# A change to a kernel

A Trainium2 kernel in raw Bass. Each change is traced through the code before it is run; then its result is given, and at the end why.

## The inputs

From the reference program:

~~~python
kernel_name = 'mk_seq_postln_d2_jaxref_r8_18b9cc'
~~~

The reference program's inputs, by name, type and shape:

~~~text
L0_attn_x: float32 [4, 1024, 128]
L0_attn_Mq: float32 [128, 512]
L0_attn_Mk: float32 [128, 512]
L0_attn_Mv: float32 [128, 128]
L0_ffn_q_w: float32 [128, 128]
L0_ffn_q_b: float32 [128]
L0_ffn_k_w: float32 [128, 64]
L0_ffn_k_b: float32 [64]
L0_ffn_v_w: float32 [128, 64]
L0_ffn_v_b: float32 [64]
L0_ffn_o_w: float32 [128, 128]
L0_ffn_o_b: float32 [128]
L0_ffn_router_w: float32 [128, 8]
L0_ffn_router_b: float32 [8]
L0_ffn_w1: float32 [8, 128, 256]
L0_ffn_b1: float32 [8, 256]
L0_ffn_w2: float32 [8, 256, 128]
L0_ffn_b2: float32 [8, 128]
L1_attn_W1: float32 [128, 128]
L1_attn_conv_w: float32 [128, 1, 3]
L1_attn_conv_b: float32 [128]
L1_attn_A: float32 [256]
L1_attn_Wb: float32 [256, 128]
L1_attn_bb: float32 [256]
L1_attn_Wc: float32 [128, 256]
L1_attn_bc: float32 [128]
L1_attn_Wd: float32 [128, 128]
L1_attn_bd: float32 [128]
L1_attn_Wdelta: float32 [256, 128]
L1_attn_bdelta: float32 [256]
L1_attn_W2: float32 [128, 128]
L1_attn_Wlast: float32 [128, 128]
L1_ffn_gate_w: float32 [8, 128]
L1_ffn_gate_b: float32 [8]
L1_ffn_w1: float32 [8, 512, 128]
L1_ffn_b1: float32 [8, 512]
L1_ffn_w2: float32 [8, 128, 512]
L1_ffn_b2: float32 [8, 128]
~~~

## The kernel

This version passes the check below. Parts that the changes do not touch are left out, as marked.

~~~python
from contextlib import ExitStack
import concourse.bass as bass
import numpy as np
from concourse import mybir
F32 = mybir.dt.float32
F32R = mybir.dt.float32r
ACT = mybir.ActivationFunctionType
ALU = mybir.AluOpType
AX = mybir.AxisListType.X
ds = bass.ds
D = 128
B, S = 4, 1024
N = B * S
TILE = 128
TILES = N // TILE
PAD = TILE
TAIL = S
BANK = 512
G = 8
EPS = 1e-5
E = 8
class Core:
    def __init__(self, nc, stack):
        self.nc, self.stack, self.sems = nc, stack, []
    def sb(self, name, shape, dt=F32, stack=None):
        return (stack or self.stack).enter_context(self.nc.sbuf_tensor(name, shape, dt))
    def ps(self, name, shape, stack):
        return stack.enter_context(self.nc.psum_tensor(name, shape, F32))
    def sem(self, name):
        self.sems.append(self.nc.alloc_semaphore(name=name))
        return self.sems[-1]
# ... lines 32 to 37 left out
    sem = core.sem(f"{name}_loaded")
# ... lines 39 to 44 left out
def layer_norm_stage(core, name, src, dst, mean_w, loads=()):
    nc = core.nc
    CH = N // BANK
    CREDIT = 2
    with ExitStack() as st:
        squared = core.sb(f"{name}_squared", [D, 2, BANK], stack=st)
        log_var = core.sb(f"{name}_log_var", [D, 2, BANK], stack=st)
        inverse = core.sb(f"{name}_inverse", [D, 2, BANK], stack=st)
        eps = core.sb(f"{name}_eps", [D, 1], stack=st)
        mean = core.ps(f"{name}_mean", [D, 2, BANK], st)
        var = core.ps(f"{name}_var", [D, 2, BANK], st)
        mean_done = core.sem(f"{name}_mean_done")
        centred_done = core.sem(f"{name}_centred_done")
        squared_done = core.sem(f"{name}_squared_done")
        var_done = core.sem(f"{name}_var_done")
        log_done = core.sem(f"{name}_log_done")
        inverse_done = core.sem(f"{name}_inverse_done")
        eps_set = core.sem(f"{name}_eps_set")
        normed = core.sem(f"{name}_normed")
        turn = core.sem(f"{name}_turn")
# ... lines 65 to 71 left out
        def tokens(c):
            return ds(c * BANK, BANK)
# ... lines 74 to 82 left out
                def means(c):
                    for p in range(2):
                        pe.wait_ge(centred_done, CREDIT + c + p - 1)
                        nc.tensor.matmul(mean[:, p, :], mean_w, src[:, tokens(c + p)],
                                         start=True, stop=True).then_inc(mean_done, 1)
                def variances(c):
                    for p in range(2):
                        pe.wait_ge(squared_done, c + p + 1)
                        pe.wait_ge(log_done, CREDIT + c + p - 1)
                        nc.tensor.matmul(var[:, p, :], mean_w, squared[:, p, :],
                                         start=True, stop=True).then_inc(var_done, 1)
# ... lines 94 to 97 left out
                def centre(c):
                    for p in range(2):
                        dve.wait_ge(mean_done, c + p + 1)
                        nc.vector.tensor_tensor(dst[:, tokens(c + p)], src[:, tokens(c + p)], mean[:, p, :],
                                                ALU.subtract).then_inc(centred_done, 1)
                def scale(c):
                    for p in range(2):
                        dve.wait_ge(inverse_done, CREDIT + c + p + 1)
                        dve.wait_ge(squared_done, c + p + 1)
                        dve.wait_ge(centred_done, CREDIT + c + p + 1)
                        nc.vector.tensor_tensor(dst[:, tokens(c + p)], dst[:, tokens(c + p)], inverse[:, p, :],
                                                ALU.mult).then_inc(normed, 1)
# ... lines 110 to 115 left out
                def square(c):
                    for p in range(2):
                        act.wait_ge(centred_done, CREDIT + c + p + 1)
                        act.wait_ge(var_done, CREDIT + c + p - 1)
                        act.sem_inc(turn, 1)
                        nc.scalar.activation(squared[:, p, :], dst[:, tokens(c + p)],
                                             ACT.Square).then_inc(squared_done, 1)
                def invert(c):
                    for p in range(2):
                        act.wait_ge(var_done, CREDIT + c + p + 1)
                        act.wait_ge(inverse_done, CREDIT + c + p - 1)
                        nc.scalar.activation(log_var[:, p, :], var[:, p, :], ACT.Ln, bias=eps[:, :]).then_inc(log_done, 1)
                    for p in range(2):
                        act.wait_ge(log_done, CREDIT + c + p + 1)
                        act.wait_ge(normed, CREDIT + c + p - 1)
                        nc.scalar.activation(inverse[:, p, :], log_var[:, p, :], ACT.Exp,
                                             scale=-0.5).then_inc(inverse_done, 1)
# ... lines 133 to 137 left out
def values_stage(core, name, xT, w_v, values, width, dve_work):
    nc = core.nc
    PER = BANK // D
# ... lines 141 to 143 left out
        copied = core.sem(f"{name}_copied")
# ... lines 145 to 178 left out
        scaled = core.sb("a_scaled", [D, G, G // 2, 96], F32, st)
# ... lines 180 to 218 left out
                def tokens(head):
                    return ds(PAD + head * TILE, TILE) if not isinstance(head, int) else slice(PAD + head * TILE, PAD + (head + 1) * TILE)
# ... lines 221 to 347 left out
KPH = 4
# ... lines 349 to 389 left out
    CH = N // BANK
    PROJECT_AT = 4
    with ExitStack() as st:
        squared = core.sb("ln0_squared", [D, 2, BANK], F32, st)
        log_var = core.sb("ln0_log_var", [D, 2, BANK], F32, st)
        inverse = core.sb("ln0_inverse", [D, 2, BANK], F32, st)
        eps = core.sb("ln0_eps", [D, 1], F32, st)
        mean = core.ps("ln0_mean", [D, 2, BANK], st)
        var = core.ps("ln0_var", [D, 2, BANK], st)
# ... lines 399 to 401 left out
        mean_done = core.sem("ln0_mean_done")
        centred = core.sem("ln0_centred")
        squared_done = core.sem("ln0_squared_done")
        var_done = core.sem("ln0_var_done")
        log_done = core.sem("ln0_log_done")
        inverse_done = core.sem("ln0_inverse_done")
        normed = core.sem("ln0_normed")
# ... lines 409 to 415 left out
        def tokens(c):
            return slice(c * BANK, (c + 1) * BANK)
# ... lines 418 to 469 left out
                def square(c):
                    act.wait_ge(centred, c + 1)
                    if c >= 2:
                        act.wait_ge(var_done, c - 1)
                    nc.scalar.activation(squared[:, c % 2, :], dst[:, tokens(c)], ACT.Square).then_inc(squared_done, 1)
                def invert(c):
                    act.wait_ge(var_done, c + 1)
                    if c >= 2:
                        act.wait_ge(inverse_done, c - 1)
                    nc.scalar.activation(log_var[:, c % 2, :], var[:, c % 2, :], ACT.Ln, bias=eps[:, :]).then_inc(log_done, 1)
                    act.wait_ge(log_done, c + 1)
                    if c >= 2:
                        act.wait_ge(normed, c - 1)
                    nc.scalar.activation(inverse[:, c % 2, :], log_var[:, c % 2, :], ACT.Exp,
                                         scale=-0.5).then_inc(inverse_done, 1)
# ... lines 485 to 510 left out
                def centre(c):
                    dve.wait_ge(mean_done, c + 1)
                    nc.vector.tensor_tensor(dst[:, tokens(c)], src[:, tokens(c)], mean[:, c % 2, :],
                                            ALU.subtract).then_inc(centred, 1)
                def scale(c):
                    dve.wait_ge(inverse_done, c + 1)
                    dve.wait_ge(squared_done, c + 1)
                    dve.wait_ge(centred, c + 1)
                    nc.vector.tensor_tensor(dst[:, tokens(c)], dst[:, tokens(c)], inverse[:, c % 2, :],
                                            ALU.mult).then_inc(normed, 1)
# ... lines 521 to 541 left out
    items, pair, at = [], 0, 0
    n = number % BLOCKS_OF
    first = n % GROUPS == 0
    last = first and number > 0
# ... lines 546 to 579 left out
        self.nc, self.tiles, self.step, self.done = core.nc, tiles, core.sem(f"{name}_step"), 0
        self.p, self.left, self.cand, self.first, self.second = (
            room[:, n * tiles * E:(n + 1) * tiles * E].rearrange("p (t e) -> p t e", e=E) for n in range(self.WIDE))
        at = self.WIDE * tiles * E
# ... lines 584 to 588 left out
    def then(self, instruction):
        self.done += 1
        instruction.then_inc(self.step, 1)
        self.dve.wait_ge(self.step, self.done)
    def wide(self, a):
        return a.unsqueeze(2).broadcast_to([TILE, self.tiles, E])
    def row(self, a):
        return a.unsqueeze(1).broadcast_to([TILE, self.tiles, E])
# ... lines 597 to 618 left out
        self.then(self.nc.vector.scalar_tensor_tensor(out=self.left, in0=self.first, scalar=-4.0,
                                                      in1=self.p, op0=ALU.mult, op1=ALU.add))
# ... lines 621 to 630 left out
def second_attention_stage(core, xT, tiles, ident, bias_out, mla, router, logits, weights, iota, gate, gate_dram,
                           x_first, loads):
    nc = core.nc
    SLOTS = 4
# ... lines 635 to 637 left out
    with ExitStack() as st:
# ... lines 639 to 647 left out
        sums = core.sb("m_sums", [D, 2, BANK], F32, st)
        divisors = core.sb("m_divisors", [D, BANK], F32, st)
        log_sum = core.sb("m_log_sum", [D, BANK], F32, st)
        inverse = core.sb("m_inverse", [D, BANK], F32, st)
# ... lines 652 to 667 left out
        log_done = core.sem("m_log_done")
        inverse_done = core.sem("m_inverse_done")
        ao_done = core.sem("m_ao_done")
        turn = core.sem("m_turn")
# ... lines 672 to 674 left out
        to_exp = core.sem("m_to_exp")
        best = BestTwo(core, values[:, :, :].rearrange("p t f -> p (t f)"), EARLY, "m_best")
        ahead = plain[0:E, :, :].rearrange("p a n -> p (a n)")
        exped = core.sem("m_exped")
# ... lines 679 to 708 left out
        with nc.Block() as block:
# ... lines 710 to 818 left out
            def _(act):
# ... lines 820 to 824 left out
                def plain_copy(batch, half, bank):
                    act.wait_ge(split_done, 2 * batch - 2 + half + 1)
                    nc.scalar.activation(plain[:, half, :], ring[:, bank, :], ACT.Identity,
                                         bias=w_group[:, D:D + 1]).then_inc(ring_taken, 1)
# ... lines 829 to 1037 left out
def experts_stage(core, x_in, w1, b1, w2, b2, gate, ident, gates, rows, gate_dram, x_first, x_parts, blocks, residual, scale,
# ... lines 1039 to 1041 left out
    CH = N // BANK
# ... lines 1043 to 1047 left out
    with ExitStack() as st:
# ... lines 1049 to 1058 left out
        to_exp = core.sem("e_to_exp")
        exped = core.sem("e_exped")
# ... lines 1061 to 1072 left out
        turned = core.sem("e_turned")
# ... lines 1074 to 1081 left out
        with nc.Block() as block:
# ... lines 1083 to 1142 left out
            def _(act):
                def gelu(n):
                    c, u, e, f = place(n)
                    act.wait_ge(up_done, n + 1)
                    nc.scalar.activation(up[:, n % R, :], up[:, n % R, :], ACT.Gelu,
                                         bias=b1[:, e * blocks + f:e * blocks + f + 1]).then_inc(act_done, 1)
# ... lines 1149 to 1225 left out
CONV_W, CONV_B, A_COL, BB_COL, BDELTA_COL, BC_COL, BD_COL, VECS = 0, 3, 4, 6, 8, 10, 11, 12
W1_AT, WDELTA_AT, WB_AT, WC_AT, WD_AT, W2_AT, WLAST_AT, BLOCKS = 0, 1, 3, 5, 7, 8, 9, 10
LOG1P = (2.0, 0.66666322, 0.40024595, 0.27965158, 0.28157778)
def convolution_stage(core, x, w, vecs, xa):
    nc = core.nc
    with ExitStack() as st:
        ps = core.ps("c_ps", [D, 2, 2, BANK], st)
        x1 = core.sb("c_x1", [D, 2, S + 2], F32, st)
        left = core.sb("c_left", [D, 2, S], F32, st)
        both = core.sb("c_both", [D, 2, S], F32, st)
# ... lines 1236 to 1243 left out
        with nc.Block() as block:
# ... lines 1245 to 1253 left out
            def silu(act, b):
                act.wait_ge(conv_done, b + 1)
                nc.scalar.activation(xa[:, b * S:(b + 1) * S], conv[:, b % 2, :], ACT.Silu,
                                     bias=vecs[:, CONV_B:CONV_B + 1]).then_inc(xa_done, 1)
# ... lines 1258 to 1290 left out
def step_size_stage(core, xa, w, vecs, a_bar, b_bar):
    nc = core.nc
    CH = N // BANK
    with ExitStack() as st:
# ... lines 1295 to 1298 left out
        size, u, positive, inverse, z, z2, delta = (
# ... lines 1300 to 1308 left out
        log_done = core.sem("d_log_done")
        inverse_done = core.sem("d_inverse_done")
# ... lines 1311 to 1318 left out
        with nc.Block() as block:
# ... lines 1320 to 1334 left out
            def _(act):
# ... lines 1336 to 1340 left out
                def inverses(c):
                    for q in range(4):
                        act.wait_ge(raw_done, 2 * c + q + 1)
                        act.wait_ge(u_done, 2 * c + q + 1)
                        nc.scalar.activation(size[:, q, :], raw[:, q, :], ACT.Abs,
                                             bias=bdelta(q)).then_inc(size_done, 1)
# ... lines 1347 to 1354 left out
                    for q in range(4):
                        act.wait_ge(log_done, 2 * c + q + 1)
                        nc.scalar.activation(inverse[:, q, :], inverse[:, q, :], ACT.Exp,
                                             scale=-1.0).then_inc(inverse_done, 1)
                def positives(c):
                    for q in range(4):
                        act.wait_ge(delta_done, 2 * c + q + 1)
                        nc.scalar.activation(positive[:, q, :], raw[:, q, :], ACT.Relu,
                                             bias=bdelta(q)).then_inc(positive_done, 1)
                def squares(c):
                    for q in range(4):
                        act.wait_ge(z_done, 2 * c + q + 5)
                        act.wait_ge(poly_done, 2 * P * (c + 2) - 3 + q)
                        nc.scalar.activation(z2[:, q, :], z[:, q, :], ACT.Square).then_inc(z2_done, 1)
                def a_bars(c):
                    for q in range(4):
                        act.wait_ge(delta_done, 2 * c + q + 5)
                        act.sem_inc(act_turn, 1)
                        nc.scalar.activation(a_bar[:, q % 2, ds(c * BANK + q // 2 * BANK, BANK)], delta[:, q, :],
                                             ACT.Exp, scale=vecs[:, A_COL + q % 2:A_COL + q % 2 + 1]).then_inc(a_done, 1)
# ... lines 1375 to 1384 left out
            def _(dve):
# ... lines 1386 to 1388 left out
                dve.sem_inc(inverse_done, 4)
# ... lines 1390 to 1392 left out
                with dve.Fori(0, CH - 1, 2) as c:
                    for k in reversed(range(P)):
                        done = P - 1 - k
                        for q in range(4):
                            if done == 0:
# ... lines 1398 to 1400 left out
                                nc.vector.tensor_scalar(poly[k % 2][:, q, :], z2[:, q, :], LOG1P[k], None,
                                                        ALU.mult).then_inc(poly_done, 1)
                            else:
# ... lines 1404 to 1406 left out
                                nc.vector.scalar_tensor_tensor(out=poly[k % 2][:, q, :], in0=poly[(k + 1) % 2][:, q, :],
                                                               scalar=LOG1P[k],
                                                               in1=(z2 if k else z)[:, q, :],
                                                               op0=ALU.add, op1=ALU.mult).then_inc(poly_done, 1)
# ... lines 1411 to 1417 left out
                    for q in range(4):
                        dve.wait_ge(delta_done, 2 * c + q + 5)
                        dve.wait_ge(raw_b_done, 2 * c + q + 5)
                        nc.vector.scalar_tensor_tensor(out=b_bar[:, q % 2, ds(c * BANK + q // 2 * BANK, BANK)], in0=raw_b[:, q, :],
                                                       scalar=vecs[:, BB_COL + q % 2:BB_COL + q % 2 + 1], in1=delta[:, q, :],
                                                       op0=ALU.add, op1=ALU.mult).then_inc(b_done, 1)
            @block.gpsimd
            def _(pool):
                with pool.Fori(0, CH - 1, 2) as c:
                    for q in range(4):
                        pool.wait_ge(inverse_done, 2 * c + q + 5)
                        pool.wait_ge(poly_done, 2 * P * (c + 2) - 3 + q)
                        pool.wait_ge(z2_done, 2 * c + q + 1)
                        nc.gpsimd.tensor_tensor(z[:, q, :], u[:, q, :], inverse[:, q, :], ALU.mult).then_inc(z_done, 1)
def state_output_stage(core, x, xa, a_bar, b_bar, w, vecs, y):
    nc = core.nc
    with ExitStack() as st:
# ... lines 1435 to 1442 left out
        bias = core.sb("o_bias", [D, 1], F32, st)
# ... lines 1444 to 1453 left out
        turn = core.sem("o_turn")
# ... lines 1455 to 1457 left out
        with nc.Block() as block:
# ... lines 1459 to 1500 left out
            def _(dve):
# ... lines 1502 to 1511 left out
                def gate(b):
                    for h in range(2):
                        dve.wait_ge(res_done, CREDIT + 2 * b + h + 1)
                        dve.wait_ge(y_done, 2 * b + h + 1)
                        nc.vector.tensor_tensor(z[:, h, :], out[:, half_of(b, h)], res[:, h, :],
                                                ALU.mult).then_inc(z_done, 1)
# ... lines 1518 to 1539 left out
            def _(pool):
                def add_x(b):
                    for h in range(2):
                        pool.wait_ge(out_done, CREDIT + 2 * b + h + 1)
                        pool.wait_ge(y_done, 2 * b + h + 1)
                        pool.sem_inc(turn, 1)
                        nc.gpsimd.tensor_tensor(x_out[:, h, :], x[:, half_of(b, h)], out[:, half_of(b, h)],
                                                ALU.add).then_inc(x_out_done, 1)
                with pool.Fori(0, B) as b:
                    add_x(b)
SORT_TILES = (N + E * (TILE - 1)) // TILE + 1
SORT_TILES += -SORT_TILES % 4
TABLE = SORT_TILES + 2
PER = BANK // D
REGION = N + TILE
UNUSED = 8
RECORD = D + 8
# ... lines 1557 to 1582 stand in the diff
            return core.sb(f"p_{label}", shape, dt, st)
        x, p, left, cand = tmp("x"), tmp("p"), tmp("left"), tmp("cand")
        first, second, gate, chosen = tmp("first"), tmp("second"), tmp("gate"), tmp("chosen")
        m0, total, inv, m1, m2, r, place = (tmp(n, [TILE, PER_BATCH]) for n in (
            "m0", "total", "inv", "m1", "m2", "r", "place"))
        slots = tmp("slots", [TILE, TILES], U32)
        counts, upto, earlier = (tmp(n, [TILE, E, PER_BATCH]) for n in ("counts", "upto", "earlier"))
        start, count, padded, end, step_rows, ones = (tmp(n, [TILE, E]) for n in (
            "start", "count", "padded", "end", "step_rows", "ones"))
        over = tmp("over", [TILE, E, TILES])
        passed, moved = tmp("passed", [TILE, TABLE, E]), tmp("moved", [TILE, TABLE, E])
        expert, base = tmp("expert", [TILE, TABLE]), tmp("base", [TILE, TABLE])
# ... lines 1595 to 1609 stand in the diff
        chosen_done = core.sem("p_chosen_done")
        ranks_done = core.sem("p_ranks_done")
        slots_done = core.sem("p_slots_done")
        step = core.sem("p_step")
        recorded = core.sem("p_recorded")
        blank_zero = core.sem("p_blank_zero")
        blank_set = core.sem("p_blank_set")
# ... lines 1617 to 1626 stand in the diff
            @block.sync
            def _(sp):
                sp.dma_start(order[:, :], loads[0]).then_inc(order_in, 16)
                for to, at in loads[1:]:
                    sp.dma_start(to, at).then_inc(loaded, 16)
                sp.wait_ge(blank_set, 1)
                last = E * REGION + (SORT_TILES - UNUSED) * TILE
                sp.dma_start(scratch[last:last + UNUSED * TILE, :].rearrange("(t p) d -> p t d", p=TILE),
                             blank[:, E:, :]).then_inc(padded_done, 16)
                sp.wait_ge(pads_known, 1)
                for e in range(E):
                    at = sp.value_load(pad_at[0:1, e:e + 1], min_val=0, max_val=E * REGION)
                    sp.dma_start(scratch[ds(at, TILE), :], blank[:, e, :]).then_inc(padded_done, 16)
                sp.wait_ge(padded_done, 16 * (E + 1))
# ... lines 1641 to 1716 stand in the diff
                def then(instruction):
                    done[0] += 1
                    instruction.then_inc(step, 1)
                    dve.wait_ge(step, done[0])
                def reduce(out, a, op):
# ... lines 1722 to 1736 stand in the diff
                    reduce(r[:, :], cand[:, :, :], ALU.max)
# ... lines 1738 to 1746 stand in the diff
                    dve.sem_inc(to_exp, 1)
                    dve.wait_ge(exped, b + 1)
                    reduce(total[:, :], p[:, :, :], ALU.add)
                    then(nc.vector.reciprocal(inv[:, :], total[:, :]))
                    tt(p[:, :, :], p[:, :, :], wide(inv), ALU.mult)
                    reduce(m1[:, :], p[:, :, :], ALU.max)
                    pick_first(first, p, m1)
                    then(nc.vector.scalar_tensor_tensor(out=left[:, :, :], in0=first[:, :, :], scalar=-4.0,
                                                        in1=p[:, :, :], op0=ALU.mult, op1=ALU.add))
                    reduce(m2[:, :], left[:, :, :], ALU.max)
                    pick_first(second, left, m2)
                    tt(first[:, :, :], first[:, :, :], second[:, :, :], ALU.add)
                    tt(gate[:, :, :], p[:, :, :], first[:, :, :], ALU.mult)
                    then(nc.vector.tensor_scalar(first[:, :, :], gate[:, :, :], 0.0, None, ALU.is_gt))
                    tt(second[:, :, :], first[:, :, :], row(iota[:, 0:E]), ALU.mult)
                    reduce(r[:, :], second[:, :, :], ALU.max)
                    tt(chosen[:, :, :], second[:, :, :], wide(r), ALU.is_equal)
                    dve.sem_inc(chosen_done, 1)
                    tt(gate[:, :, :], gate[:, :, :], chosen[:, :, :], ALU.mult)
                    nc.vector.tensor_reduce(records[:, tiles, D], gate[:, :, :], AX, ALU.add).then_inc(recorded, 1)
                def put(b):
                    tiles = slice(b * PER_BATCH, (b + 1) * PER_BATCH)
                    by_tile = [TILE, PER_BATCH * E]
                    dve.wait_ge(ranks_done, b + 1)
                    then(nc.vector.tensor_scalar(counts[:, :, :], ranks[:, 1, 0:PER_BATCH * E]
                                                 .rearrange("p (t e) -> p e t", e=E), float(TILE), None, ALU.mult))
                    then(nc.vector.tensor_tensor_scan(upto[:, :, :].rearrange("p e t -> p (e t)"), resets,
                                                      counts[:, :, :].rearrange("p e t -> p (e t)"), 0.0, ALU.mult, ALU.add))
                    tt(earlier[:, :, :], upto[:, :, :], counts[:, :, :], ALU.subtract)
                    tt(left[:, :, :], ranks[:, 0, 0:PER_BATCH * E].rearrange("p (t e) -> p t e", e=E),
                       earlier[:, :, :].rearrange("p e t -> p t e"), ALU.add)
                    tt(left[:, :, :], left[:, :, :], row(start[:, :]), ALU.add)
                    tt(left[:, :, :], left[:, :, :], chosen[:, :, :], ALU.mult)
                    reduce(place[:, :], left[:, :, :], ALU.add)
                    nc.vector.tensor_copy(slots[:, tiles], place[:, :]).then_inc(slots_done, 1)
                    tt(start[:, :], start[:, :], upto[:, :, PER_BATCH - 1], ALU.add)
                def table():
                    then(nc.vector.tensor_copy(pad_at[0:1, :], start[0:1, :]))
                    dve.sem_inc(pads_known, 1)
                    tt(count[:, :], start[:, :], region, ALU.subtract)
                    shape = [TILE, E, TILES]
                    tt(over[:, :, :], count[:, :].unsqueeze(2).broadcast_to(shape),
                       tile_rows[:, 0:TILES].unsqueeze(1).broadcast_to(shape), ALU.is_gt)
                    reduce(padded[:, :], over[:, :, :], ALU.add)
                    then(nc.vector.tensor_scalar(padded[:, :], padded[:, :], float(TILE), None, ALU.mult))
                    then(nc.vector.tensor_tensor_scan(end[:, :], ones[:, :], padded[:, :], 0.0, ALU.mult, ALU.add))
                    then(nc.vector.tensor_scalar(step_rows[:, :], padded[:, :], -1.0, float(REGION), ALU.mult, ALU.add))
                    tt(step_rows[:, E - 1:E], step_rows[:, E - 1:E], end[:, E - 1:E], ALU.add)
                    shape = [TILE, TABLE, E]
                    tt(passed[:, :, :], tile_rows.unsqueeze(2).broadcast_to(shape),
                       end[:, :].unsqueeze(1).broadcast_to(shape), ALU.is_ge)
                    reduce(expert[:, :], passed[:, :, :], ALU.add)
                    then(nc.vector.tensor_scalar(tile_expert[0:1, :], expert[0:1, :], float(E - 1), None, ALU.min))
# ... lines 1800 to 1821 stand in the diff
                nc.gpsimd.memset(blank[:, :, :], 0.0).then_inc(blank_zero, 1)
                pool.wait_ge(blank_zero, 1)
# ... lines 1824 to 1830 stand in the diff
                        nc.gpsimd.indirect_dma_start(scratch, bass.IndirectOffsetOnAxis(ap=slots[:, t:t + 1], axis=0),
                                                     records[:, t, :], None).then_inc(scattered, 16)
                pool.wait_ge(scattered, 16 * TILES)
def sorted_experts_stage(core, scratch, tile_expert, tile_base, w1, w2, b2, ident, out):
    nc = core.nc
    HIDDEN = w2.shape[2]
# ... lines 1837 to 1839 left out
    RING = 4
    SLOTS = 3
    with ExitStack() as st:
        records = core.sb("f_records", [TILE, SORT_TILES, RECORD], F32, st)
# ... lines 1844 to 1848 left out
        biased = core.sb("f_biased", [TILE, RING, D], F32, st)
# ... lines 1850 to 1852 left out
        log_var = core.sb("f_log_var", [TILE, RING], F32, st)
        inverse = core.sb("f_inverse", [TILE, RING], F32, st)
        shift = core.sb("f_shift", [TILE, RING], F32, st)
        normed = core.sb("f_normed", [TILE, RING, D], F32, st)
        eps = core.sb("f_eps", [D, 1], F32, st)
        turned = core.ps("f_turned", [D, 2, PER, TILE], st)
# ... lines 1859 to 1864 left out
        turned_done = core.sem("f_turned_done")
# ... lines 1866 to 1875 left out
        log_done = core.sem("f_log_done")
        inverse_done = core.sem("f_inverse_done")
# ... lines 1878 to 1880 left out
        with nc.Block() as block:
            @block.sync
            def _(sp):
                for t in range(SORT_TILES):
                    at = sp.value_load(tile_base[0:1, t:t + 1], min_val=0, max_val=E * REGION + (SORT_TILES - 1) * TILE)
                    sp.dma_start(records[:, t, :], scratch[ds(at, TILE), :]).then_inc(loaded[t // PER], 16)
# ... lines 1887 to 1889 left out
            def _(pe):
                def turn(c):
                    pe.wait_ge(weighted_done, c + 1)
                    if c >= 2:
                        pe.wait_ge(xs_done, c - 1)
                    for t in range(PER):
                        last = nc.tensor.transpose(turned[:, c % 2, t, :], weighted[:, c % 2, t, :], ident)
                    last.then_inc(turned_done, 1)
# ... lines 1898 to 1931 left out
            def _(act):
                def copy(c):
                    act.wait_ge(turned_done, c + 1)
                    if c >= SLOTS:
                        act.wait_ge(up_done, (c - SLOTS + 1) * PER)
                    nc.scalar.activation(xs[:, c % SLOTS, :, :], turned[:, c % 2, :, :], ACT.Copy).then_inc(xs_done, 1)
                def invert(t):
                    act.wait_ge(mean_var_done, t + 1)
                    nc.scalar.activation(log_var[:, t % RING:t % RING + 1], mean_var[:, t % RING, 1:2], ACT.Ln,
                                         bias=eps[:, :]).then_inc(log_done, 1)
                    act.wait_ge(log_done, t + 1)
                    if t >= RING:
                        act.wait_ge(normed_done, t - RING + 1)
                    nc.scalar.activation(inverse[:, t % RING:t % RING + 1], log_var[:, t % RING:t % RING + 1], ACT.Exp,
                                         scale=-0.5).then_inc(inverse_done, 1)
                def normalize(t):
# ... lines 1948 to 1950 left out
                    nc.scalar.activation(normed[:, t % RING, :], total[:, t % RING, :], ACT.Identity,
                                         bias=shift[:, t % RING:t % RING + 1],
                                         scale=inverse[:, t % RING:t % RING + 1]).then_inc(normed_done, 1)
# ... lines 1954 to 1957 left out
                for t in range(SORT_TILES):
# ... lines 1959 to 1963 left out
                    for f in range(BY_ACT):
                        last = nc.scalar.activation(low[:, t % 2, f, :], low_ps[:, t % 2, f * TILE:(f + 1) * TILE], ACT.Relu,
                                                    bias=weights[:, t % SLOTS, HIDDEN * D + f:HIDDEN * D + f + 1])
# ... lines 1967 to 1977 left out
            def _(dve):
                def fetch(t):
# ... lines 1980 to 1983 left out
                    nc.vector.tensor_scalar(weights[:, t % SLOTS, :], w1[:, ds(e, 1), :].rearrange("p a n -> p (a n)"), 1.0,
                                            None, ALU.mult).then_inc(fetched, 1)
                def weigh(c):
                    dve.wait_ge(loaded[c], 16 * PER)
                    if c >= 2:
                        dve.wait_ge(turned_done, c - 1)
                    of = slice(c * PER, (c + 1) * PER)
                    nc.vector.tensor_tensor(weighted[:, c % 2, :, :], records[:, of, 0:D],
                                            records[:, of, D:D + 1].broadcast_to([TILE, PER, D]),
                                            ALU.mult).then_inc(weighted_done, 1)
# ... lines 1994 to 2018 left out
                def negate(t):
                    dve.wait_ge(inverse_done, t + 1)
                    nc.vector.scalar_tensor_tensor(out=shift[:, t % RING:t % RING + 1], in0=mean_var[:, t % RING, 0:1],
                                                   scalar=-1.0, in1=inverse[:, t % RING:t % RING + 1], op0=ALU.mult,
                                                   op1=ALU.mult).then_inc(shift_done, 1)
                nc.vector.memset(eps[:, :], EPS).then_inc(eps_set, 1)
# ... lines 2025 to 2046 left out
            def _(pool):
# ... lines 2048 to 2055 left out
                def scatter(t):
                    pool.wait_ge(normed_done, t + 1)
                    nc.gpsimd.indirect_dma_start(out, bass.IndirectOffsetOnAxis(ap=records[:, t, D + 1:D + 2].bitcast(U32), axis=0),
                                                 normed[:, t % RING, :], None).then_inc(scattered[t % RING], 16)
# ... lines 2060 to 2067 left out
def build(nc, a, out, scratch, results):
    with ExitStack() as stack:
        core = Core(nc, stack)
# ... lines 2071 to 2075 left out
        turn_and_route = core.sb("turn_and_route", [D, D + 2 * E])
        iota = core.sb("iota_sb", [D, 2 * E])
        logits = core.sb("logits", [TILE, TILES, E])
        mean_w, ident = consts[:, 128:256], consts[:, 256:384]
# ... lines 2080 to 2111 left out
        tokens_x, tokens_y = xT[:, PAD:PAD + N], y[:, S:S + N]
# ... lines 2113 to 2122 left out
        with ExitStack() as st:
            w = core.sb("s_w", [D, BLOCKS, D], F32, st)
            vecs = core.sb("s_vecs", [D, VECS], F32, st)
            xa = core.sb("s_xa", [D, N], F32, st)
            layer_norm_stage(core, "ln1", tokens_x, tokens_y, mean_w, [(w[:, :, :], a["s_w"]), (vecs[:, :], a["s_vecs"])])
            convolution_stage(core, tokens_y, w, vecs, xa)
            with ExitStack() as st2:
                a_bar = core.sb("s_a_bar", [D, 2, N], F32, st2)
                b_bar = core.sb("s_b_bar", [D, 2, N], F32, st2)
                step_size_stage(core, xa, w, vecs, a_bar, b_bar)
                state_output_stage(core, tokens_y, xa, a_bar, b_bar, w, vecs, tokens_x)
        with ExitStack() as st:
            w1 = core.sb("e1_w1", [D, E, 4 * D + 4], F32, st)
            w2 = core.sb("e1_w2", [D, E, 4, D], F32, st)
            b2 = core.sb("e1_b2", [D, E, D], F32, st)
            order = core.sb("e1_order", [D, a["order"].shape[1]], F32, st)
            tile_expert = core.sb("tile_expert", [1, TABLE], I32, st)
# ... lines 2140 to 2146 stand in the diff
            sorted_experts_stage(core, scratch, tile_expert, tile_base, w1, w2, b2, ident, out)
def preparation(core, xT, y, w_k, k_init, less_one):
    nc = core.nc
    ready = core.sem("prepared")
    def dve_work(dve):
        nc.vector.memset(xT[:, 0:PAD], 0.0).then_inc(ready, 1)
        nc.vector.memset(xT[:, PAD + N:PAD + N + TAIL], 0.0).then_inc(ready, 1)
        nc.vector.memset(y[:, S + N:], 0.0).then_inc(ready, 1)
        nc.vector.tensor_scalar(w_k[:, :, :], w_k[:, :, :], 0.125, None, ALU.mult).then_inc(ready, 1)
        nc.vector.tensor_copy(k_init[:, :], less_one.broadcast_to([D, S])).then_inc(ready, 1)
        dve.wait_ge(ready, 5)
    return dve_work
def host_consts():
    c = np.zeros((D, 384), np.float32)
    row = np.arange(D)
    c[:, 0] = -1.0 * ((row % 32 == MAX_ROWS) | (row % 32 == MAX_ROWS + 1))
# ... lines 2163 to 2165 left out
def layouts(inp):
# ... lines 2167 to 2176 left out
        at = 32 * (head % HG) + KPH * (head // HG)
# ... lines 2178 to 2190 left out
    def router(w, b):
# ... lines 2192 to 2195 left out
    iota = np.broadcast_to(np.concatenate([np.arange(1, E + 1), np.arange(E, 0, -1)]), (D, 2 * E))
    row = np.arange(D)
    order = np.concatenate([
# ... lines 2199 to 2231 left out
def kernel(**inputs):
# ... lines 2233 to 2239 left out
    scratch = nc.dram_tensor("sorted_tokens", (E * REGION + SORT_TILES * TILE, RECORD), F32).ap()
# ... lines 2241 to 2244 left out
~~~

## The check

Each version is built for the chip and then run in the instruction-level simulator with its race detector on. The run must end, and the outputs must be finite and agree with the reference within bounds. A version can fail by a data race, a semaphore race, a deadlock, NaN or inf, wrong values, a read of memory that it has not written, or a refusal by the build. The simulator fills memory that was never written with NaN and refuses most reads of bytes that still belong to an earlier tile.

## Change 1, to the kernel above

~~~diff
--- before.py
+++ after.py
@@ -1557,26 +1557,27 @@
 DUMP = E + UNUSED
 U32 = mybir.dt.uint32
 I32 = mybir.dt.int32
-def place_stage(core, src, dst, mean_w, ident, router, order, iota, records, scratch, tile_expert, tile_base, loads):
+def place_stage(core, src, mean_w, ident, router, order, iota, records, scratch, tile_expert, tile_base, loads):
     nc = core.nc
-    CH = N // BANK
     PER_BATCH = TILES // B
-    BATCH_CHUNKS = CH // B
+    WIDTH = D + E
+    IN_BANK = 3
+    BANKS = -(-PER_BATCH // IN_BANK)
+    FIRST = 3
     before, resets = order[:, 0:D], order[:, D:D + E * PER_BATCH]
     at = D + E * PER_BATCH
     tile_rows, rows_of_out = order[:, at:at + TABLE], order[:, at + TABLE:at + TABLE + TILES + DUMP]
     region = order[:, at + TABLE + TILES + DUMP:at + TABLE + TILES + DUMP + E]
     with ExitStack() as st:
-        squared = core.sb("p_squared", [D, 2, BANK], F32, st)
-        log_var = core.sb("p_log_var", [D, 2, BANK], F32, st)
-        inverse = core.sb("p_inverse", [D, 2, BANK], F32, st)
+        squared = core.sb("p_squared", [TILE, D], F32, st)
+        sums = core.sb("p_sums", [TILE, 2, PER_BATCH], F32, st)
+        log_var = core.sb("p_log_var", [TILE, 2, PER_BATCH], F32, st)
+        inverse = core.sb("p_inverse", [TILE, 2, PER_BATCH], F32, st)
+        turn_w = core.sb("p_turn_w", [D, WIDTH], F32, st)
         eps = core.sb("p_eps", [D, 1], F32, st)
         blank = core.sb("p_blank", [TILE, DUMP, RECORD], F32, st)
         pad_at = core.sb("p_pad_at", [1, E], I32, st)
-        mean = core.ps("p_mean", [D, 2, BANK], st)
-        var = core.ps("p_var", [D, 2, BANK], st)
-        turned = core.ps("p_turned", [TILE, 2, BANK], st)
-        logits = core.ps("p_logits", [TILE, BANK], st)
+        turned = core.ps("p_turned", [TILE, 2, BANKS, BANK], st)
         ranks = core.ps("p_ranks", [TILE, 2, BANK // 2], st)
         big = [TILE, PER_BATCH, E]
         def tmp(label, shape=big, dt=F32):
@@ -1595,15 +1596,15 @@
         eps_set = core.sem("p_eps_set")
         loaded = core.sem("p_loaded")
         order_in = core.sem("p_order_in")
-        mean_done = core.sem("p_mean_done")
-        centred_done = core.sem("p_centred_done")
+        centre_made = core.sem("p_centre_made")
+        route_done = core.sem("p_route_done")
+        route_copied = core.sem("p_route_copied")
+        turned_done = core.sem("p_turned_done")
         squared_done = core.sem("p_squared_done")
-        var_done = core.sem("p_var_done")
         log_done = core.sem("p_log_done")
         inverse_done = core.sem("p_inverse_done")
-        normed = core.sem("p_normed")
-        turned_done = core.sem("p_turned_done")
         copied = core.sem("p_copied")
+        scaled = core.sem("p_scaled")
         biased = core.sem("p_biased")
         to_exp = core.sem("p_to_exp")
         exped = core.sem("p_exped")
@@ -1617,10 +1618,14 @@
         pads_known = core.sem("p_pads_known")
         padded_done = core.sem("p_padded_done")
         scattered = core.sem("p_scattered")
-        def tokens(c):
-            return slice(c * BANK, (c + 1) * BANK)
         def wide(a):
             return a[:, :].unsqueeze(2).broadcast_to(big)
+        def of_tile(t, start, stop):
+            at = t % PER_BATCH % IN_BANK * WIDTH
+            return turned[:, t // PER_BATCH % 2, t % PER_BATCH // IN_BANK, at + start:at + stop]
+        def in_bank_of(t):
+            within = t % PER_BATCH
+            return t - within + min((within // IN_BANK + 1) * IN_BANK, PER_BATCH)
         def row(a):
             return a.unsqueeze(1).broadcast_to(big)
         with nc.Block() as block:
@@ -1641,76 +1646,67 @@
                 sp.wait_ge(loaded, 16 * (len(loads) - 1))
             @block.tensor
             def _(pe):
-                def means(c):
-                    if c >= 2:
-                        pe.wait_ge(centred_done, c - 1)
-                    nc.tensor.matmul(mean[:, c % 2, :], mean_w, src[:, tokens(c)], start=True,
-                                     stop=True).then_inc(mean_done, 1)
-                def variances(c):
-                    pe.wait_ge(squared_done, c + 1)
-                    if c >= 2:
-                        pe.wait_ge(log_done, c - 1)
-                    nc.tensor.matmul(var[:, c % 2, :], mean_w, squared[:, c % 2, :], start=True,
-                                     stop=True).then_inc(var_done, 1)
-                def turn(c):
-                    pe.wait_ge(normed, c + 1)
-                    if c >= 2:
-                        pe.wait_ge(copied, c - 1)
-                    if c % BATCH_CHUNKS == 0 and c:
-                        pe.wait_ge(biased, c // BATCH_CHUNKS)
-                    for t in range(4):
-                        tile = dst[:, (4 * c + t) * TILE:(4 * c + t + 1) * TILE]
-                        at = (4 * c + t) % PER_BATCH * E
-                        nc.tensor.matmul(logits[:, at:at + E], tile, router[:, 0:E], start=True, stop=True)
-                        last = nc.tensor.transpose(turned[:, c % 2, t * TILE:(t + 1) * TILE], tile, ident)
-                    last.then_inc(turned_done, 1)
+                def turn(b):
+                    for t in range(b * PER_BATCH, (b + 1) * PER_BATCH):
+                        if b >= 2:
+                            pe.wait_ge(copied, in_bank_of(t) - 2 * PER_BATCH)
+                        nc.tensor.matmul(of_tile(t, 0, WIDTH), src[:, t * TILE:(t + 1) * TILE], turn_w[:, :], start=True,
+                                         stop=True).then_inc(turned_done, 1)
                 def rank(b):
                     pe.wait_ge(chosen_done, b + 1)
                     of = chosen[:, :, :].rearrange("p t e -> p (t e)")
                     nc.tensor.matmul(ranks[:, 0, 0:PER_BATCH * E], before, of, start=True, stop=True)
                     nc.tensor.matmul(ranks[:, 1, 0:PER_BATCH * E], mean_w, of, start=True,
                                      stop=True).then_inc(ranks_done, 1)
+                pe.wait_ge(centre_made, 1)
+                nc.tensor.matmul(ranks[:, 0, 0:E], turn_w[:, 0:D], router[:, 0:E], start=True, stop=True).then_inc(route_done, 1)
+                pe.wait_ge(route_copied, 1)
+                turn(0)
+                turn(1)
                 pe.wait_ge(order_in, 16)
-                for s in range(CH + 3):
-                    if s < CH:
-                        means(s)
-                    if 1 <= s <= CH:
-                        variances(s - 1)
-                    if s >= 4 and s % BATCH_CHUNKS == 0:
-                        rank(s // BATCH_CHUNKS - 2)
-                    if 2 <= s < CH + 2:
-                        turn(s - 2)
+                for b in range(B):
+                    rank(b)
+                    if b + 2 < B:
+                        turn(b + 2)
             @block.scalar
             def _(act):
-                def square(c):
-                    act.wait_ge(centred_done, c + 1)
-                    if c >= 2:
-                        act.wait_ge(var_done, c - 1)
-                    nc.scalar.activation(squared[:, c % 2, :], dst[:, tokens(c)], ACT.Square).then_inc(squared_done, 1)
-                def invert(c):
-                    act.wait_ge(var_done, c + 1)
-                    nc.scalar.activation(log_var[:, c % 2, :], var[:, c % 2, :], ACT.Ln, bias=eps[:, :]).then_inc(log_done, 1)
-                    act.wait_ge(log_done, c + 1)
-                    if c >= 2:
-                        act.wait_ge(normed, c - 1)
-                    nc.scalar.activation(inverse[:, c % 2, :], log_var[:, c % 2, :], ACT.Exp,
+                def square(t):
+                    act.wait_ge(turned_done, in_bank_of(t))
+                    if t:
+                        act.wait_ge(squared_done, t)
+                    b = t // PER_BATCH
+                    if b >= 2:
+                        act.wait_ge(log_done, b - 1)
+                    nc.scalar.activation(squared[:, :], of_tile(t, 0, D), ACT.Square,
+                                         accum_out=sums[:, b % 2, t % PER_BATCH:t % PER_BATCH + 1]).then_inc(squared_done, 1)
+                def invert(b):
+                    act.wait_ge(squared_done, (b + 1) * PER_BATCH)
+                    nc.scalar.activation(log_var[:, b % 2, :], sums[:, b % 2, :], ACT.Ln, bias=eps[:, :],
+                                         scale=1.0 / D).then_inc(log_done, 1)
+                    act.wait_ge(log_done, b + 1)
+                    if b >= 2:
+                        act.wait_ge(biased, b - 1)
+                    nc.scalar.activation(inverse[:, b % 2, :], log_var[:, b % 2, :], ACT.Exp,
                                          scale=-0.5).then_inc(inverse_done, 1)
-                def copy(c):
-                    act.wait_ge(turned_done, c + 1)
-                    nc.scalar.activation(records[:, 4 * c:4 * c + 4, 0:D],
-                                         turned[:, c % 2, :].rearrange("p (t d) -> p t d", d=D), ACT.Copy).then_inc(copied, 1)
+                def scale(t):
+                    b = t // PER_BATCH
+                    act.wait_ge(scaled, b * BANKS + t % PER_BATCH // IN_BANK + 1)
+                    nc.scalar.activation(records[:, t, 0:D], of_tile(t, 0, D), ACT.Copy,
+                                         scale=inverse[:, b % 2, t % PER_BATCH:t % PER_BATCH + 1]).then_inc(copied, 1)
                 act.preload_act_table_set("natural_log_exp_and_others")
                 act.wait_ge(eps_set, 1)
-                for s in range(CH + 2):
-                    if s < CH:
-                        square(s)
-                    if 1 <= s <= CH:
-                        invert(s - 1)
-                    if s >= 2:
-                        copy(s - 2)
-                    if s >= 3 and s % BATCH_CHUNKS == 1:
-                        act.wait_ge(to_exp, s // BATCH_CHUNKS)
-                        nc.scalar.activation(p[:, :, :], x[:, :, :], ACT.Exp).then_inc(exped, 1)
+                for b in range(B):
+                    tiles = range(b * PER_BATCH, (b + 1) * PER_BATCH)
+                    for t in tiles:
+                        square(t)
+                    invert(b)
+                    act.wait_ge(inverse_done, b + 1)
+                    for t in tiles[:FIRST]:
+                        scale(t)
+                    act.wait_ge(to_exp, b + 1)
+                    nc.scalar.activation(p[:, :, :], x[:, :, :], ACT.Exp).then_inc(exped, 1)
+                    for t in tiles[FIRST:]:
+                        scale(t)
             @block.vector
             def _(dve):
                 done = [0]
@@ -1722,15 +1718,6 @@
                     then(nc.vector.tensor_reduce(out, a, AX, op))
                 def tt(out, a, b, op):
                     then(nc.vector.tensor_tensor(out, a, b, op))
-                def centre(c):
-                    dve.wait_ge(mean_done, c + 1)
-                    nc.vector.tensor_tensor(dst[:, tokens(c)], src[:, tokens(c)], mean[:, c % 2, :],
-                                            ALU.subtract).then_inc(centred_done, 1)
-                def scale(c):
-                    dve.wait_ge(inverse_done, c + 1)
-                    dve.wait_ge(squared_done, c + 1)
-                    nc.vector.tensor_tensor(dst[:, tokens(c)], dst[:, tokens(c)], inverse[:, c % 2, :],
-                                            ALU.mult).then_inc(normed, 1)
                 def pick_first(out, a, m):
                     tt(cand[:, :, :], a[:, :, :], wide(m), ALU.is_equal)
                     tt(cand[:, :, :], cand[:, :, :], row(iota[:, E:2 * E]), ALU.mult)
@@ -1738,9 +1725,16 @@
                     tt(out[:, :, :], cand[:, :, :], wide(r), ALU.is_equal)
                 def choose(b):
                     tiles = slice(b * PER_BATCH, (b + 1) * PER_BATCH)
-                    dve.wait_ge(turned_done, BATCH_CHUNKS * (b + 1))
-                    nc.vector.tensor_tensor(x[:, :, :], logits[:, 0:PER_BATCH * E].rearrange("p (t e) -> p t e", e=E),
-                                            row(router[:, E:2 * E]), ALU.add).then_inc(biased, 1)
+                    dve.wait_ge(turned_done, (b + 1) * PER_BATCH)
+                    dve.wait_ge(inverse_done, b + 1)
+                    for bank in range(BANKS):
+                        n = min(IN_BANK, PER_BATCH - bank * IN_BANK)
+                        at = slice(bank * IN_BANK, bank * IN_BANK + n)
+                        of_bank = turned[:, b % 2, bank, 0:n * WIDTH].rearrange("p (t c) -> p t c", c=WIDTH)
+                        nc.vector.tensor_tensor(x[:, at, :], of_bank[:, :, D:], inverse[:, b % 2, at].unsqueeze(2)
+                                                .broadcast_to([TILE, n, E]), ALU.mult).then_inc(scaled, 1)
+                    dve.wait_ge(scaled, (b + 1) * BANKS)
+                    nc.vector.tensor_tensor(x[:, :, :], x[:, :, :], row(router[:, E:2 * E]), ALU.add).then_inc(biased, 1)
                     dve.wait_ge(biased, b + 1)
                     reduce(m0[:, :], x[:, :, :], ALU.max)
                     tt(x[:, :, :], x[:, :, :], wide(m0), ALU.subtract)
@@ -1800,22 +1794,18 @@
                     tt(moved[:, :, :], passed[:, :, :], step_rows[:, :].unsqueeze(1).broadcast_to(shape), ALU.mult)
                     reduce(base[:, :], moved[:, :, :], ALU.add)
                     tt(tile_base[0:1, :], base[0:1, :], tile_rows[0:1, :], ALU.add)
+                nc.vector.tensor_tensor(turn_w[:, 0:D], ident, mean_w, ALU.subtract).then_inc(centre_made, 1)
                 nc.vector.memset(eps[:, :], EPS).then_inc(eps_set, 1)
+                dve.wait_ge(route_done, 1)
+                nc.vector.tensor_copy(turn_w[:, D:], ranks[:, 0, 0:E]).then_inc(route_copied, 1)
                 then(nc.vector.memset(ones[:, :], 1.0))
                 nc.vector.memset(records[:, :, D + 2:], 0.0).then_inc(recorded, 1)
-                for s in range(CH + 3):
-                    if s < CH:
-                        centre(s)
-                    if s == 0:
-                        dve.wait_ge(order_in, 16)
-                        nc.vector.tensor_copy(records[:, :, D + 1].bitcast(U32), rows_of_out[:, 0:TILES]).then_inc(recorded, 1)
-                        then(nc.vector.tensor_copy(start[:, :], region))
-                    if s >= 4 and s % BATCH_CHUNKS == 0:
-                        put(s // BATCH_CHUNKS - 2)
-                    if 1 <= s <= CH:
-                        scale(s - 1)
-                    if s >= 3 and s % BATCH_CHUNKS == 1 and s // BATCH_CHUNKS <= B:
-                        choose(s // BATCH_CHUNKS - 1)
+                dve.wait_ge(order_in, 16)
+                nc.vector.tensor_copy(records[:, :, D + 1].bitcast(U32), rows_of_out[:, 0:TILES]).then_inc(recorded, 1)
+                then(nc.vector.tensor_copy(start[:, :], region))
+                for b in range(B):
+                    choose(b)
+                    put(b)
                 table()
             @block.gpsimd
             def _(pool):
@@ -1824,7 +1814,7 @@
                 pool.wait_ge(order_in, 16)
                 nc.gpsimd.tensor_copy(blank[:, :, D + 1].bitcast(U32), rows_of_out[:, TILES:]).then_inc(blank_set, 1)
                 for b in range(B):
-                    pool.wait_ge(copied, BATCH_CHUNKS * (b + 1))
+                    pool.wait_ge(copied, PER_BATCH * (b + 1))
                     pool.wait_ge(recorded, 3 + b)
                     pool.wait_ge(slots_done, b + 1)
                     for t in range(b * PER_BATCH, (b + 1) * PER_BATCH):
@@ -2140,7 +2130,7 @@
             tile_base = core.sb("tile_base", [1, TABLE], I32, st)
             with ExitStack() as st2:
                 records = core.sb("p_records", [TILE, TILES, RECORD], F32, st2)
-                place_stage(core, tokens_x, tokens_y, mean_w, ident, turn_and_route[:, D:], order, iota, records, scratch,
+                place_stage(core, tokens_x, mean_w, ident, turn_and_route[:, D:], order, iota, records, scratch,
                             tile_expert, tile_base,
                             [a["order"], (w1[:, :, :], a["e1_w1"]), (w2[:, :, :, :], a["e1_w2"]),
                              (b2[:, :, :].rearrange("p e d -> p (e d)"), a["e1_b2"].partition_broadcast(D))])
~~~

### Trace

1. Hunks in order.
- Signature and constants: `dst` dropped; `WIDTH` = 136, `IN_BANK` = 3, `BANKS` = ceil(8/3) = 3, `FIRST` = 3; `CH` and `BATCH_CHUNKS` gone.
- Buffers: `squared` [128,128], `sums`, `log_var` and `inverse` [128,2,8], new `turn_w` [128,136]. PSUM `mean`, `var`, `logits` removed; `turned` becomes [128,2,3,512].
- Semaphores: `mean_done`, `centred_done`, `var_done`, `normed` out; `centre_made`, `route_done`, `route_copied`, `scaled` in.
- Helpers: `of_tile`, `in_bank_of` added; `tokens` removed.
- PE: a route matmul, `turn(b)` per tile, `rank(b)` reordered.
- ACT: per-tile `square` with `accum_out`, per-batch `invert`, `scale` into `records`, Exp in the middle.
- DVE: `centre` and `scale` removed; `choose` scales logits by bank; `turn_w` built; main loop is choose, put.
- Pool: `copied` threshold is now 8 per batch. Caller drops `tokens_y`.

2. Space. `turned` takes 2*3*2048 = 12288 bytes, `ranks` 2048, together 7 banks of 8; before it was 2+2+2+1+1 = 8. The third tile in a bank ends at column 3*136 = 408, inside 512, so no matmul crosses a bank. SBUF shrinks: three 4 KiB buffers go, and about 1.2 KiB comes.

3. Arithmetic. `turn_w[:, 0:D]` = ident - mean_w, call it C. Is lhsT oriented correctly? `nc.tensor.matmul(ranks[:, 0, 0:E], turn_w[:, 0:D], router[:, 0:E])` gives C.T R, and C is symmetric for a constant averaging matrix. The tile matmul has src [D, tokens] as lhsT, so its output is [tokens, 136]: centred tokens, then centred logits. `sums` is the sum of squares; `scale=1.0 / D` and the eps bias give ln(var + eps); Exp at -0.5 gives the inverse deviation. Logits times inverse plus bias equals the old product on normalized tokens. Consistent.

4. Start-up. DVE writes `turn_w[:, 0:D]`, centre_made = 1. PE waits for it, writes `ranks`, route_done = 1. DVE waits, copies into `turn_w[:, D:]`, route_copied = 1; PE waits before `turn(0)`. Both halves are written before the wide read, and the DVE read of `ranks` precedes `rank(0)` through the same wait.

5. PE reuse of `turned`. Batches 0 and 1 take halves 0 and 1 with no wait, on fresh banks. For t=16, `in_bank_of` = 16+3 = 19, minus 16 gives copied >= 3: tiles 0 to 2, the entire old bank. For t=19: 22-16 = 6. For t=22: min(9,8) = 8, so 24-16 = 8. For t=31: 32-16 = 16. Could DVE still be reading a bank? Its read increments `scaled`, and ACT waits `scaled, b * BANKS + t % PER_BATCH // IN_BANK + 1` before each copy, so copied implies the DVE read is finished. Squares are earlier ACT work, waited through `squared_done` in `invert`.

6. Bank conflicts while PE writes. `square(t)` waits `turned_done, in_bank_of(t)`: square(0) needs 3, square(6) needs 8, square(24) needs 27. So PE has finished the whole bank, not merely this tile. The Trainium skill says PSUM must be guarded by bank and quadrant, and that matmuls complete in program order, so the count identifies the tiles.

7. ACT against DVE in PSUM. DVE waits `inverse_done, b + 1`, hence all eight squares are over. DVE then reads bank 0; ACT's first `scale(0)` needs scaled 3b+1, so bank 0 is released; DVE may be on bank 1 while ACT reads bank 0. `scale(3)` comes after to_exp, and carries its own `scaled` wait too. During choose(b), squares of b+1 touch the other half. No overlap on a bank.

8. Does `start=True` three times in one bank harm the earlier tiles? The Trainium skill says first_mm clears bits, not data; each tile is a single-matmul group with nothing to accumulate afterwards. Closed for data.

9. ACT buffers. `squared` is one buffer: `squared_done, t` orders the overwrites. `sums[:, b % 2]` for b=2 waits log_done >= 1, the Ln of batch 0. `log_var` at b=2: its reader Exp was waited by `inverse_done` in the loop. `inverse` at b=2: DVE readers precede biased >= 1; ACT's own scale reads of batch 0 are covered because square(23) needs turned_done 24, and PE issued t=23 only after copied >= 8. All four columns of waits hold.

10. DVE buffers. `x` in choose(1) is overwritten after `exped, 1`, so the ACT read is over. The three bank products are joined by `scaled, (b + 1) * BANKS` = 3, 6, 9, 12 before the bias add, and `biased` before the reduction. `p` is rewritten only after `to_exp`, incremented after DVE's earlier reads were each waited by `then`. `chosen` is rewritten in choose(1) after put(0) waited ranks_done 1; `ranks` is rewritten by rank(1) after chosen_done 2, which follows put(0).

11. `recorded`: memset 1, row copy 2, then one per choose; Pool waits 3+b, and `copied` 8, 16, 24, 32 matches 32 scale calls. The columns 0:128, 128, 129 and 130: are written by separate instructions without overlap. `order_in` is waited by DVE before `rows_of_out` and by PE before `before`.

12. Deadlock search. PE: turn 0, turn 1, rank 0 needs choose(0); choose(0) needs inverse_done 1 and exped 1; ACT offers Exp after three scales, which need scaled 1 only. turn(2) needs copied 8, which ACT produces after Exp 0. rank(1) needs choose(1), requiring inverse_done 2 and exped 2; ACT batch 1 depends on turn(1), already issued. ACT batch 2 needs turned_done 19 from turn(2) and biased 1. The tail, rank(2) and rank(3), needs choose(2) and choose(3). No cycle.

13. Operand legality. DVE products take one PSUM and one SBUF operand. GpSimd touches no PSUM. Activation scale as a [P,1] pointer with `ACT.Copy`: `normalize` uses such a scale with Identity; the Trainium skill gives every ACTIVATE a per-partition scale, but mentions special operand handling for Copy, a small residue. `accum_out` sums along the free dimension; whether it adds to old bytes of `sums` is not stated, another small residue.

14. Leftover names: `tokens`, `dst`, `CH` and `BATCH_CHUNKS` have no remaining use in `place_stage`, and `tokens_y` has no later printed reader.

15. Weighing. No fault was found. The riskiest access is PE's rewrite of a `turned` bank in turn(2), closed by `pe.wait_ge(copied, in_bank_of(t) - 2 * PER_BATCH)` together with ACT's `scaled` wait. The residue is in step 13, the operand handling of Copy and of the accumulator. The forecast is that the version passes.

Verdict before the run: it passes the check (chance of passing: 85 in 100).

### Result

The version passed the check. It also gave the right result on a Trainium2 chip.

## Why change 1 passed

A near version failed with a data race:

~~~text
PsumBankConflict: PSUM bank conflict (core 0): Activation READ(p_turned) and the earlier PE WRITE(p_turned) both use PSUM bank 0, partitions 0-31, and nothing orders them: the earlier instruction is PE instruction #8074 and engine Activation is only synchronized with PE instructions through #8072.
Prior Instruction I-16963 :  PE Matmult out=[dt.float32@p_turned_set+272:[[3072, 128], [1, 136]]] in=[dt.float32@p_turn_w_set:[[136, 128], [1, 136]], dt.float32@xT_set+384:[[5248, 128], [1, 128]]] start_tensor_calc=True stop_tensor_calc=True tile_size=(128, 128) tile_position=(0, 0)  update:S[p_turned_done]++1
[cut]
~~~

From that version to this one:

~~~diff
--- before.py
+++ after.py
@@ -1624,4 +1624,7 @@
             at = t % PER_BATCH % IN_BANK * WIDTH
             return turned[:, t // PER_BATCH % 2, t % PER_BATCH // IN_BANK, at + start:at + stop]
+        def in_bank_of(t):
+            within = t % PER_BATCH
+            return t - within + min((within // IN_BANK + 1) * IN_BANK, PER_BATCH)
         def row(a):
             return a.unsqueeze(1).broadcast_to(big)
@@ -1647,6 +1650,5 @@
                     for t in range(b * PER_BATCH, (b + 1) * PER_BATCH):
                         if b >= 2:
-                            pe.wait_ge(copied, t - 2 * PER_BATCH + 1)
-                            pe.wait_ge(biased, b - 1)
+                            pe.wait_ge(copied, in_bank_of(t) - 2 * PER_BATCH)
                         nc.tensor.matmul(of_tile(t, 0, WIDTH), src[:, t * TILE:(t + 1) * TILE], turn_w[:, :], start=True,
                                          stop=True).then_inc(turned_done, 1)
@@ -1670,5 +1672,5 @@
             def _(act):
                 def square(t):
-                    act.wait_ge(turned_done, t + 1)
+                    act.wait_ge(turned_done, in_bank_of(t))
                     if t:
                         act.wait_ge(squared_done, t)
@@ -1689,4 +1691,5 @@
                 def scale(t):
                     b = t // PER_BATCH
+                    act.wait_ge(scaled, b * BANKS + t % PER_BATCH // IN_BANK + 1)
                     nc.scalar.activation(records[:, t, 0:D], of_tile(t, 0, D), ACT.Copy,
                                          scale=inverse[:, b % 2, t % PER_BATCH:t % PER_BATCH + 1]).then_inc(copied, 1)
~~~

The easiest place to break is the sharing of one PSUM bank by three tiles of `turned` among PE, ACT and DVE. The near version waited per tile: `act.wait_ge(turned_done, t + 1)`. With `square(0)` satisfied by one increment, ACT could read bank 0 while PE still wrote that bank's later tiles. The message shows this: the PE write starts at element 272, which is 2*136, the third tile of bank 0, with the `src` operand at +384 = 128 + 2*128, so t = 2. PE instruction #8074 is that write and Activation is synchronized only through #8072, two matmuls back, so the reader is likely `square(0)`.

Here `act.wait_ge(turned_done, in_bank_of(t))` asks for 3 before tiles 0 to 2, 6 before 3 to 5, 8 before 6 and 7. The rule, that two engines may not use one bank and quadrant at once even at different columns, comes from the message and from the Trainium skill's PSUM page.

The same widening guards PE's rewrite, `copied, in_bank_of(t) - 2 * PER_BATCH`, and the added `scaled` wait keeps ACT's copy off a bank that DVE still reads. No run shows those two failing (not run).

The trace in hindsight. The forecast was right. Step 6 decided it: whole-bank counts 3, 8 and 27 for tiles 0, 6 and 24 recount correctly; steps 5 and 7 close the other two pairings.

Step 9 also recounts correctly. Tile 23 is 23-16 = 7 within its batch, so `in_bank_of` is 24 and PE waits for `copied` 24-16 = 8, which counts all eight `scale` reads of batch 0's `inverse`. `square(23)` waits for `turned_done` 24, and `invert(2)` rewrites that half of `inverse` only after it; DVE's reads are covered by `act.wait_ge(biased, b - 1)`.

The result settles step 13's doubts about Copy's scale and `accum_out` for these inputs, in simulator and on chip. Step 3 assumed `mean_w` constant, whose filling is left out.

To carry over. When several tiles are packed into one PSUM bank and quadrant, and the other engine does not wait for this engine between them, check that every cross-engine wait counts to the last tile of the bank, not to the tile being read or rewritten.
